# A change to a kernel

A Trainium2 kernel in raw Bass. Each change is traced through the code before it is run; then its result is given, and at the end why.

## The inputs

From the reference program:

~~~python
kernel_name = 'mk_decoder_preln_d2_seqx_r8_73dbb5'
~~~

The reference program's inputs, by name, type and shape:

~~~text
x: float32 [16, 56, 256]
ctx_2048: float32 [16, 1500, 256]
mask_BxSx4224_bf0: bool [16, 56, 528]
L0_attn_W_qkv: float32 [8192, 256]
L0_attn_W_z: float32 [4096, 256]
L0_attn_W_b: float32 [32, 256]
L0_attn_W_a: float32 [32, 256]
L0_attn_conv_w: float32 [8192, 4]
L0_attn_dt_bias: float32 [32]
L0_attn_A_log: float32 [32]
L0_attn_norm_w: float32 [128]
L0_attn_W_out: float32 [256, 4096]
L0_xattn_wq: float32 [256, 256]
L0_xattn_wk: float32 [256, 256]
L0_xattn_wv: float32 [256, 256]
L0_xattn_wo: float32 [256, 256]
L0_ffn_gate_w: float32 [8, 256]
L0_ffn_w1: float32 [8, 512, 256]
L0_ffn_w2: float32 [8, 256, 512]
L0_ffn_w3: float32 [8, 512, 256]
L1_attn_Wq: float32 [256, 256]
L1_attn_bq: float32 [256]
L1_attn_Wk: float32 [128, 256]
L1_attn_bk: float32 [128]
L1_attn_Wv: float32 [128, 256]
L1_attn_bv: float32 [128]
L1_attn_Wo: float32 [256, 256]
L1_attn_bo: float32 [256]
L1_attn_rand_matrix: float32 [8, 16]
L1_xattn_Wq: float32 [256, 2048]
L1_xattn_Wk: float32 [256, 512]
L1_xattn_Wv: float32 [256, 512]
L1_xattn_Wo: float32 [2048, 256]
L1_xattn_q_norm_w: float32 [128]
L1_xattn_k_norm_w: float32 [128]
L1_ffn_W_r: float32 [8, 256]
L1_ffn_b_r: float32 [8]
L1_ffn_W1: float32 [1024, 256]
L1_ffn_b1: float32 [1024]
L1_ffn_W2: float32 [256, 1024]
L1_ffn_b2: float32 [256]
L1_ffn_A1: float32 [8, 8, 256]
L1_ffn_B1: float32 [8, 1024, 8]
L1_ffn_A2: float32 [8, 8, 1024]
L1_ffn_B2: float32 [8, 256, 8]
~~~

## The kernel

This version passes the check below. Parts that the changes do not touch are left out, as marked.

~~~python
from collections import namedtuple
from contextlib import ExitStack
import numpy as np
import concourse.bass as bass
from concourse import mybir
F32 = mybir.dt.float32
F32R = mybir.dt.float32r
ALU = mybir.AluOpType
ACT = mybir.ActivationFunctionType
AX = mybir.AxisListType
BATCH, SEQ, HID = 16, 56, 256
PAIRS = BATCH // 2
PT = 2 * SEQ
TOK = BATCH * SEQ
HALF = TOK // 2
# ... lines 16 to 19 left out
NK, DK, NV, KC = 16, 128, 32, 4
# ... lines 21 to 24 left out
SYS = PAIRS * GV
UNITS = PAIRS * GV // 4
BLK = SEQ // 2
# ... lines 28 to 36 left out
AH, AHKV, AD = 16, 8, 16
AF = AD // 2
QKH = AH + AHKV
# ... lines 40 to 44 left out
def sb(nc, ctx, name, shape, dt=F32):
    return ctx.enter_context(nc.sbuf_tensor(f"{name}_sb", list(shape), dt))
# ... lines 47 to 52 left out
def sems(nc, ctx, tag, names, pairs="", slots=""):
# ... lines 54 to 58 left out
def load_constants(nc, k, t):
    with ExitStack() as ctx:
# ... lines 61 to 68 left out
        def _(pool):
            nc.gpsimd.memset(k.ones[:], 1.0).then_inc(s.filled, 1)
            nc.gpsimd.memset(k.minus_half[:], -0.5).then_inc(s.filled, 1)
            nc.gpsimd.memset(k.half[:], 0.5).then_inc(s.filled, 1)
# ... lines 73 to 82 left out
def layernorm(nc, k, tag, loads, early=(), keep=None):
    with ExitStack() as ctx:
# ... lines 85 to 93 left out
        def _(sp):
            for dst, src in loads:
                sp.dma_start(dst, src).then_inc(s.loaded, 16)
            for dst, src, landed in early:
                sp.dma_start(dst, src).then_inc(landed, 16)
            sp.wait_ge(s.loaded, 16 * len(loads))
        @block.vector
        def _(dve):
# ... lines 102 to 112 left out
            for b in (1, 3):
                dve.wait_ge(s.turned, b + 1)
                nc.vector.tensor_copy(k.xnT[:, b % CC, (b // CC) * HALF:(b // CC + 1) * HALF],
                                      ps[:, b, 0:HALF]).then_inc(s.copied, 1)
# ... lines 117 to 131 left out
        def _(act):
            for b in (0, 2):
                act.wait_ge(s.turned, b + 1)
                nc.scalar.copy(k.xnT[:, b % CC, (b // CC) * HALF:(b // CC + 1) * HALF],
                               ps[:, b, 0:HALF]).then_inc(s.copied, 1)
# ... lines 137 to 139 left out
def gdn_gates(nc, k, t, gdn):
    with ExitStack() as ctx:
# ... lines 142 to 156 left out
        s = sems(nc, ctx, "gg", "product expb onep a_ready absa expa lna rate dt_ready done")
        block = ctx.enter_context(nc.Block())
        psv = ps[0:PT, 0, :].rearrange("q (p n) -> q p n", p=PAIRS)
        @block.tensor
        def _(pe):
            for p in range(PAIRS):
                for c in range(CC):
                    last = nc.tensor.matmul(psv[:, p, :], k.xnT[:, c, p * PT:(p + 1) * PT], wba[:, c, :],
                                            start=(c == 0), stop=(c == CC - 1))
            last.then_inc(s.product, 1)
        @block.scalar
        def _(act):
            act.wait_ge(s.product, 1)
            nc.scalar.activation(exp_b[:], psv[:, :, 0:NV], ACT.Exp, scale=-1.0).then_inc(s.expb, 1)
            nc.scalar.activation(rate[:], rows[:, NV:2 * NV], ACT.Exp).then_inc(s.rate, 1)
            act.wait_ge(s.absa, 1)
            nc.scalar.activation(exp_a[:], absa[:], ACT.Exp, scale=-1.0).then_inc(s.expa, 1)
            act.wait_ge(s.expa, 1)
            nc.scalar.activation(ln_a[:], exp_a[:], ACT.Ln, bias=1.0).then_inc(s.lna, 1)
        @block.vector
        def _(dve):
            dve.wait_ge(s.expb, 1)
            nc.vector.tensor_tensor(a[:], psv[:, :, NV:2 * NV],
                                    rows[:, 0:NV].unsqueeze(1).broadcast_to([PT, PAIRS, NV]), ALU.add)\
                .then_inc(s.a_ready, 1)
            dve.wait_ge(s.a_ready, 1)
            nc.vector.scalar_tensor_tensor(out=absa[:], in0=a[:], scalar=-1.0, in1=a[:],
                                           op0=ALU.mult, op1=ALU.max).then_inc(s.absa, 1)
            dve.wait_ge(s.expb, 1)
            nc.vector.tensor_scalar_add(onep[:], exp_b[:], 1.0).then_inc(s.onep, 1)
            dve.wait_ge(s.onep, 1)
            nc.vector.reciprocal(k.beta[:], onep[:]).then_inc(s.done, 1)
            dve.wait_ge(s.lna, 1)
            nc.vector.scalar_tensor_tensor(out=dt[:], in0=a[:], scalar=0.0, in1=ln_a[:],
                                           op0=ALU.max, op1=ALU.add).then_inc(s.dt_ready, 1)
            dve.wait_ge(s.dt_ready, 1)
            dve.wait_ge(s.rate, 1)
            nc.vector.scalar_tensor_tensor(out=k.logdecay[:], in0=dt[:], scalar=-1.0,
                                           in1=rate[:].unsqueeze(1).broadcast_to([PT, PAIRS, NV]),
                                           op0=ALU.mult, op1=ALU.mult).then_inc(s.done, 1)
            dve.wait_ge(s.done, 2)
def gdn_project(nc, k, t, grp, s, ctx):
# ... lines 199 to 205 stand in the diff
    nk = sb(nc, ctx, "gp_nk", [PT, PAIRS])
    proj = pb(nc, ctx, "gp_proj", 4)
    psk = pb(nc, ctx, "gp_psk", 2)
    psv = pb(nc, ctx, "gp_psv", 2)
    block = ctx.enter_context(nc.Block())
# ... lines 211 to 216 stand in the diff
    @block.sync
    def _(sp):
        for h in range(1, GK):
            if h >= 2:
                sp.wait_ge(s.conv_done, 4 * (grp * GK + h - 1))
            sp.dma_start(w[h % 2][:], t["gdn_w"][grp * GK + h]).then_inc(s.w_in[h % 2], 16)
    @block.tensor
    def _(pe):
# ... lines 225 to 234 stand in the diff
            pe.wait_ge(s.squared, 2 * n + which + 1)
            pe.wait_ge(s.v_done, 4 * n)
            for p in range(PAIRS):
                last = nc.tensor.matmul(psv[0:PT, 1, which * PAIRS + p:which * PAIRS + p + 1],
                                        sq[:, which, p * PT:(p + 1) * PT], k.ones[:, 0:1],
                                        start=True, stop=True)
            if which == 1:
                last.then_inc(s.ssq, 1)
        def products(h, n, quads):
            for gp in quads:
                pe.wait_ge(s.gm_done, 4 * n + (gp - 1 if gp >= 2 else 0))
                for e in range(2):
                    p = 2 * gp + e
                    last = nc.tensor.matmul(psk[0:PT, gp % 2, e * 2 * PT:(e + 1) * 2 * PT],
                                            conv[:, h % 2, 0, p * PT:(p + 1) * PT],
                                            conv[:, h % 2, 0:2, p * PT:(p + 1) * PT], start=True, stop=True)
                last.then_inc(s.kq_done, 1)
        def turn_values(h, n, tiles):
            for q in tiles:
                pe.wait_ge(s.conv_done, 4 * n + 3 + q // 2)
                if q == 1:
                    pe.wait_ge(s.nsq_ready, n + 1)
                pe.wait_ge(s.v_done, 4 * n + (q - 1 if q >= 2 else 0))
                for e in range(HPAIRS):
                    p = (q % 2) * HPAIRS + e
                    last = nc.tensor.transpose(psv[0:PT, q % 2, e * 128:(e + 1) * 128],
                                               conv[:, h % 2, 2 + q // 2, p * PT:(p + 1) * PT], k.ident[:])
                last.then_inc(s.v_turned[h % 2], 1)
        for new, old, n in heads():
            for part in range(4):
                for e in range(2):
                    if new is not None:
                        project(new, n, 2 * part + e)
                    if old is not None and part == 0:
                        norms(old, n - 1, e)
                if old is not None:
                    if part < 2:
                        products(old, n - 1, (2 * part, 2 * part + 1))
                    else:
                        turn_values(old, n - 1, (2 * part - 4, 2 * part - 3))
    @block.scalar
    def _(act):
        for h in range(GK):
            n = grp * GK + h
            if h >= 2:
                act.wait_ge(s.kq_done, 4 * (n - 1))
# ... lines 281 to 306 stand in the diff
            dve.wait_ge(s.roots, 2 * n)
            nc.vector.tensor_scalar_max(nsq[:], psv[0:PT, 1, 0:2 * PAIRS].rearrange("q (w p) -> q w p", w=2),
                                        1e-24).then_inc(s.nsq_ready, 1)
            dve.wait_ge(s.nsq_ready, n + 1)
            nc.vector.reciprocal(k.rnk2[:, h, :], nsq[:, 0, :]).then_inc(s.rnk2, 1)
        def mask(h, n, quads):
            for gp in quads:
                dve.wait_ge(s.kq_done, 4 * n + gp + 1)
                nc.vector.tensor_tensor(k.gmtt[:, h * PAIRS * 2 * PT:(h + 1) * PAIRS * 2 * PT]
                                        .rearrange("q (p w) -> q p w", p=PAIRS)[:, 2 * gp:2 * gp + 2, :],
                                        psk[0:PT, gp % 2, 0:4 * PT].rearrange("q (e w) -> q e w", e=2),
                                        k.kqmask[:].unsqueeze(1).broadcast_to([PT, 2, 2 * PT]),
                                        ALU.mult).then_inc(s.gm_done, 1)
        def values(h, n, tiles):
            dve.wait_ge(s.roots, 2 * n + 2)
            for q in tiles:
                dve.wait_ge(s.v_turned[h % 2], 4 * (grp * 2 + h // 2) + q + 1)
                nc.vector.tensor_tensor(k.v[:, h * VPK + q // 2, (q % 2) * HPAIRS:(q % 2 + 1) * HPAIRS, :],
# ... lines 325 to 332 stand in the diff
                    if part == 0:
                        norms(old, n - 1)
                    if part < 2:
                        mask(old, n - 1, (2 * part, 2 * part + 1))
                    else:
                        values(old, n - 1, (2 * part - 4, 2 * part - 3))
                if new is not None:
                    convolve(new, n, part)
    @block.gpsimd
    def _(pool):
        for new, old, n in heads():
            if old is not None:
                pool.wait_ge(s.nsq_ready, n)
                pool.wait_ge(s.v_done, 4 * (n - 1))
                nc.gpsimd.tensor_tensor(nk[:], nsq[:, 0, :], k.half[0:PT, 0:PAIRS], ALU.pow).then_inc(s.roots, 1)
                nc.gpsimd.tensor_tensor(k.rnq[:, old, :], nsq[:, 1, :], k.minus_half[0:PT, 0:PAIRS],
                                        ALU.pow).then_inc(s.roots, 1)
            if new is not None:
                pool.wait_ge(s.ssq, n)
                for which in range(2):
                    pool.wait_ge(s.conv_done, 4 * n + which + 1)
                    nc.gpsimd.tensor_tensor(sq[:, which, :], conv[:, new % 2, which, :], conv[:, new % 2, which, :],
                                            ALU.mult).then_inc(s.squared, 1)
class ContextValues:
    SLOTS = 3
    def __init__(self, nc, k, t, s, ctx, tag, ps, first, tiles_before):
        self.nc, self.k, self.t, self.s, self.ps = nc, k, t, s, ps
        self.first, self.first_piece, self.before = *first, tiles_before
        self.w = sb(nc, ctx, f"{tag}_wv", [128, CC, XKV * XD])
        self.raw = sb(nc, ctx, f"{tag}_vraw", [128, self.SLOTS, CC, 256])
        self.stage = sb(nc, ctx, f"{tag}_vstage", [128, 2, XKV * XD])
    def load_weights(self, sp):
        sp.dma_start(self.w[:], self.t["x_wv"]).then_inc(self.s.v_w, 16)
    def load(self, act, y):
        if y >= self.SLOTS:
            act.wait_ge(self.s.v_ps, self.before + 2 * (y - self.SLOTS + 1))
        act.dma_start(self.raw[:, y % self.SLOTS], self.t["c_pieces"][self.first_piece + y]).then_inc(self.s.v_raw[y % self.SLOTS], 16)
    def product(self, pe, x, uses_before):
        y = x // 2
        slot = y % self.SLOTS
        if x % 2 == 0:
            pe.wait_ge(self.s.v_raw[slot], uses_before * 16 + 16 * (y // self.SLOTS + 1))
        if x >= 2:
            pe.wait_ge(self.s.v_staged, self.before + x - 1)
        for c in range(CC):
            last = self.nc.tensor.matmul(self.ps[:, x % 2, :], self.raw[:, slot, c, x % 2 * KT:x % 2 * KT + 128],
                                         self.w[:, c, :], start=(c == 0), stop=(c == CC - 1))
        last.then_inc(self.s.v_ps, 1)
    def evict(self, act, x, tiles):
# ... lines 382 to 384 left out
        self.nc.scalar.copy(self.stage[:, x % 2, :], self.ps[:, x % 2, :]).then_inc(self.s.v_staged, 1)
# ... lines 386 to 393 left out
def gdn_systems_and_solve(nc, k, t, grp, s, ctx):
# ... lines 395 to 398 left out
    prod = sb(nc, ctx, "gv_prod", [2 * SYS, 2, BLK, BLK])
# ... lines 400 to 412 left out
    def return_systems(eng, half):
        eng.wait_ge(s.t_out[half], 16 * (grp + 1))
        eng.wait_ge(s.zeroed, grp + 1)
        for b in range(2):
            r0 = half * SEQ + b * BLK
            eng.dma_start(k.tt[r0:r0 + BLK, :, r0:r0 + BLK],
                          k.scratch_t[half, b].rearrange("m r c -> r m c")).then_inc(s.t_in, 16)
    @block.sync
    def _(sp):
# ... lines 422 to 424 left out
        for part in range(4):
# ... lines 426 to 428 left out
            for half in range(2):
                for b in range(2):
                    r0 = half * SEQ + b * BLK
                    sp.dma_start(k.scratch_a[half, b, m].rearrange("m r c -> r m c"),
                                 k.apt[r0:r0 + BLK, 0, m, r0:r0 + BLK]).then_inc(s.a_out, 16)
        sp.wait_ge(s.a_out, 256 * (grp + 1))
        for half in range(2):
            sp.dma_start(flat(asys[half * SYS:(half + 1) * SYS]),
                         k.scratch_a[half].rearrange("b m r c -> m b (r c)")).then_inc(s.a_in, 16)
        sp.wait_ge(s.z, upto(PAIRS - 1))
        sp.dma_start(wz, t["gdn_wz"][grp][:, :, 512:1024]).then_inc(s.wz_in, 16)
        sp.wait_ge(s.solved, (BLK - 1) * (grp + 1))
        for half in range(2):
            sp.dma_start(k.scratch_t[half].rearrange("b m r c -> m b (r c)"),
                         flat(tsys[half * SYS:(half + 1) * SYS])).then_inc(s.t_out[half], 16)
        return_systems(sp, 0)
    @block.gpsimd
    def _(pool):
# ... lines 447 to 452 left out
        nc.gpsimd.memset(tsys[:], 0.0).then_inc(s.t_zero, 1)
        pool.wait_ge(s.t_zero, 2 * grp + 1)
# ... lines 455 to 457 left out
        nc.gpsimd.tensor_tensor(flat(tsys[:])[:, :, 0:BLK * BLK:BLK + 1], ones, ones, ALU.mult).then_inc(s.t_zero, 1)
        nc.gpsimd.memset(k.gmtt[:], 0.0).then_inc(s.zeroed, 1)
        made.finish(pool, TILES)
        pool.wait_ge(s.t_in, 64 * (grp + 1))
    @block.tensor
    def _(pe):
# ... lines 464 to 472 left out
        for q in range(2):
            pe.wait_ge(s.wz_in, 32 * grp + 16 * (q + 1))
            for p in range(PAIRS):
# ... lines 476 to 478 left out
                for c in range(CC):
                    last = nc.tensor.matmul(ps[0:PT, u % 2, :], k.xnT[:, c, p * PT:(p + 1) * PT], wz[:, c, :],
# ... lines 481 to 485 left out
    def _(act):
        for y in range(made.SLOTS):
            made.load(act, y)
        act.wait_ge(s.lead, 3 * grp + 2)
# ... lines 490 to 505 left out
    def _(dve):
        nc.vector.memset(dec[0][:, :, 0:1], 1.0).then_inc(s.lead, 1)
        nc.vector.memset(dec[1][:, :, 0:1], 1.0).then_inc(s.lead, 1)
        nc.vector.tensor_tensor(cs[:].rearrange("q p (h e) -> q p h e", e=VPK),
                                k.beta[:, :, bass.ds(grp * GV, GV)].rearrange("q p (h e) -> q p h e", e=VPK),
                                k.rnk2[:].rearrange("q h p -> q p h").unsqueeze(3)
                                .broadcast_to([PT, PAIRS, GK, VPK]), ALU.mult).then_inc(s.lead, 1)
        with dve.Fori(0, PAIRS) as p:
            for j in range(2):
                dve.wait_ge(s.lead, 3 * grp + 3)
# ... lines 516 to 526 left out
        dve.wait_ge(s.a_in, 32 * (grp + 1))
        nc.vector.tensor_copy(aturn, asys[:].rearrange("m b j c -> m b c j")).then_inc(s.a_turned, 1)
        dve.wait_ge(s.t_zero, 2 * grp + 2)
        dve.wait_ge(s.a_turned, grp + 1)
        for c in range(1, BLK):
            if c > 1:
                dve.wait_ge(s.solved, (BLK - 1) * grp + c - 1)
            nc.vector.tensor_tensor(prod[:, :, 0:c, 0:c], tsys[:, :, 0:c, 0:c],
                                    aturn[:, :, c, 0:c].unsqueeze(2).broadcast_to([2 * SYS, 2, c, c]),
                                    ALU.mult).then_inc(s.prod, 1)
            dve.wait_ge(s.prod, (BLK - 1) * grp + c)
            nc.vector.tensor_reduce(tsys[:, :, 0:c, c], prod[:, :, 0:c, 0:c], AX.X, ALU.add)\
                .then_inc(s.solved, 1)
def gdn_output(nc, k, t, grp, s, ctx):
# ... lines 541 to 557 left out
    Y, R, W, O, T, OUT = (0, 1), (2, 3), 4, 5, 6, 7
# ... lines 559 to 633 left out
    def _(act):
        for i in range(UNITS + 6):
            u = i
            if u < UNITS:
# ... lines 638 to 640 left out
                nc.scalar.copy(y[:, u % 3, :], ps[0:PT, Y[u % 2], :]).then_inc(s.y_ready, 1)
# ... lines 642 to 646 left out
            if u == 0:
                act.wait_ge(s.wo_in, 16 * grp + 16)
                nc.scalar.mul(wo[:], wo[:], k.normw[:]).then_inc(s.wo_scaled, 1)
            u = i - 5
            if 0 <= u < UNITS:
# ... lines 652 to 654 left out
                nc.scalar.copy(ogT[:, u % 2, :], ps[:, T, 0:4 * PT]).then_inc(s.ogT, 1)
# ... lines 656 to 682 left out
                nc.vector.tensor_tensor(w[:], ps[0:PT, W, :], y[:, u % 3, :], ALU.add).then_inc(s.w_ready, 1)
            u = i - 3
            if 0 <= u < UNITS:
                dve.wait_ge(s.osq, upto(u))
                dve.wait_ge(s.mean, upto(u - 1))
                nc.vector.tensor_reduce(ssq[:], quad(osq[:]), AX.X, ALU.add).then_inc(s.ssq_o, 1)
                dve.wait_ge(s.ogn, upto(u - 1))
                nc.vector.tensor_tensor(og[:], ps[0:PT, O, :], k.gate[:, u, :], ALU.mult).then_inc(s.og, 1)
            u = i - 6
            if 0 <= u < UNITS and u % 2:
                p = u // 2
                dve.wait_ge(s.out, upto(u))
                nc.vector.tensor_tensor(k.x[:, p, :], k.x[:, p, :], ps[0:PT, OUT, 0:HID], ALU.add)\
                    .then_inc(s.added, 1)
    @block.gpsimd
    def _(pool):
        pool.wait_ge(s.rq, 2 * grp + 2)
        for i in range(UNITS + 6):
            u = i - 3
            if 0 <= u < UNITS:
                p, q, m = unit(u)
                pool.wait_ge(s.ssq_o, upto(u))
                nc.gpsimd.tensor_tensor(mean[:], ssq[:], rq2[:, p, q * 4:q * 4 + 4], ALU.mult).then_inc(s.mean, 1)
                pool.wait_ge(s.mean, upto(u))
                nc.gpsimd.tensor_tensor(eps[:], mean[:], k.eps6[0:PT, 0:4], ALU.add).then_inc(s.eps, 1)
                pool.wait_ge(s.eps, upto(u))
                nc.gpsimd.tensor_tensor(root[:], eps[:], k.minus_half[0:PT, 0:4], ALU.pow).then_inc(s.root, 1)
                pool.wait_ge(s.root, upto(u))
                nc.gpsimd.tensor_tensor(fac[:], root[:], rq[:, p, q * 4:q * 4 + 4], ALU.mult).then_inc(s.fac, 1)
                pool.wait_ge(s.fac, upto(u))
                pool.wait_ge(s.og, upto(u))
                pool.wait_ge(s.turned, upto(u - 1))
                nc.gpsimd.tensor_tensor(quad(ogn[:]), quad(og[:]), fac[:].unsqueeze(2).broadcast_to([PT, 4, 128]),
                                        ALU.mult).then_inc(s.ogn, 1)
        pool.wait_ge(s.w_in[0], 32 * grp + 48)
def gated_delta_rule(nc, k, t):
    with ExitStack() as ctx:
        k.beta = sb(nc, ctx, "beta", [PT, PAIRS, NV])
        k.logdecay = sb(nc, ctx, "logdecay", [PT, PAIRS, NV])
        k.after = sb(nc, ctx, "after", [PT, PT])
        k.upto = sb(nc, ctx, "upto", [PT, PT])
        k.kqmask = sb(nc, ctx, "kqmask", [PT, 2 * PT])
# ... lines 725 to 731 stand in the diff
        k.v = sb(nc, ctx, "values", [PT, GV, PAIRS, 128])
        k.gmtt = sb(nc, ctx, "gmtt", [PT, GK * PAIRS * 2 * PT])
        k.tt = k.gmtt[:].rearrange("q (m w) -> q m w", w=PT)
        k.apt = sb(nc, ctx, "apt", [PT, 2, SYS, PT])
        k.rnk2 = sb(nc, ctx, "rnk2", [PT, GK, PAIRS])
        k.rnq = sb(nc, ctx, "rnq", [PT, GK, PAIRS])
        k.scratch_a = nc.dram_tensor("scratch_a", [2, 2, SYS, BLK, BLK], F32, kind="Internal").ap()
        k.scratch_t = nc.dram_tensor("scratch_t", [2, 2, SYS, BLK, BLK], F32, kind="Internal").ap()
        with nc.Fori(0, GROUPS) as grp:
            with ExitStack() as inner:
                gdn_project(nc, k, t, grp, s, inner)
            with ExitStack() as both:
                k.gate = sb(nc, both, "gates", [PT, UNITS, 512])
                for part in (gdn_systems_and_solve, gdn_output):
                    with ExitStack() as inner:
                        part(nc, k, t, grp, s, inner)
def context_loads(k, t, p):
    for e in range(2):
        yield k.kvT[:, p % 2, e], t["c_ctxT"][2 * p + e][:, :, 0:CTX], k.ca.t_in[p % 2]
    for e in range(2):
        yield k.kv[:, p % 2, e], t["c_ctx"][2 * p + e], k.ca.n_in[p % 2]
def context_projections(nc, k, t):
    with ExitStack() as ctx:
        wq = sb(nc, ctx, "cp_wq", [128, CC, HID])
        wk = sb(nc, ctx, "cp_wk", [128, CC, HID])
        wv = sb(nc, ctx, "cp_wv", [128, CC, HID])
        layernorm(nc, k, "ln1", [(wq[:], t["c_wq"]), (wk[:], t["c_wk"]), (wv[:], t["c_wv"]), (k.wo[:], t["c_wo"])],
                  early=[load for p in range(2) for load in context_loads(k, t, p)])
        ps = pb(nc, ctx, "cp_ps", 8)
        s = sems(nc, ctx, "cp", "product even odd padded")
        block = ctx.enter_context(nc.Block())
        @block.gpsimd
        def _(pool):
            nc.gpsimd.memset(k.qP[:, :, :, SEQ:], 0.0).then_inc(s.padded, 1)
            pool.wait_ge(s.padded, 1)
        @block.tensor
        def _(pe):
            for n in range(16):
                if n >= 8:
                    pe.wait_ge((s.even, s.odd)[n % 2], (n - 8) // 2 + 1)
                if n < 8:
                    w, f, half = (wq, wk)[n // 4], n // 2 % 2, n % 2
                    for c in range(CC):
                        last = nc.tensor.matmul(ps[:, n, 0:HALF], w[:, c, f * 128:(f + 1) * 128],
                                                k.xnT[:, c, half * HALF:(half + 1) * HALF],
                                                start=(c == 0), stop=(c == CC - 1))
                else:
                    for e in range(2):
                        b = 2 * (n - 8) + e
                        for c in range(CC):
                            last = nc.tensor.matmul(ps[0:SEQ, n % 8, e * HID:(e + 1) * HID],
                                                    k.xnT[:, c, b * SEQ:(b + 1) * SEQ], wv[:, c, :],
                                                    start=(c == 0), stop=(c == CC - 1))
                last.then_inc(s.product, 1)
        def evacuate(eng, n, copy, scaled):
            eng.wait_ge(s.product, n + 1)
            done = (s.even, s.odd)[n % 2]
            if n < 4:
                f, half = n // 2, n % 2
                scaled(k.qP[:, f, half * PAIRS:(half + 1) * PAIRS, 0:SEQ],
                       ps[:, n, 0:HALF].rearrange("d (b n) -> d b n", n=SEQ), 1 / 16).then_inc(done, 1)
            elif n < 8:
                copy(k.knT[:, n // 2 % 2, n % 2 * HALF:(n % 2 + 1) * HALF], ps[:, n, 0:HALF]).then_inc(done, 1)
            else:
                copy(k.vnew[:, 2 * (n - 8):2 * (n - 8) + 2, :].rearrange("q b d -> q (b d)"),
                     ps[0:SEQ, n % 8, :]).then_inc(done, 1)
        @block.scalar
        def _(act):
            for n in range(0, 16, 2):
                evacuate(act, n, nc.scalar.copy, nc.scalar.mul)
# ... lines 802 to 805 left out
def context_softmax(nc, k, t):
    KEYS = CTX + SEQ
# ... lines 808 to 811 left out
    with ExitStack() as ctx:
# ... lines 813 to 829 left out
        def _(sp):
            for p in range(2, PAIRS):
                loads = list(context_loads(k, t, p))
                sp.wait_ge(s.scored, p - 1)
                for dst, src, landed in loads[0:2]:
                    sp.dma_start(dst, src).then_inc(landed, 16)
                sp.wait_ge(s.pv, p - 1)
                for dst, src, landed in loads[2:4]:
                    sp.dma_start(dst, src).then_inc(landed, 16)
        @block.tensor
        def _(pe):
            def scores(p, spans):
                if 0 in spans:
                    pe.wait_ge(k.ca.t_in[p % 2], 32 * (p // 2) + 32)
# ... lines 844 to 850 left out
                if 3 in spans:
                    for c in range(CC):
                        for e in range(2):
                            b = 2 * p + e
                            last = nc.tensor.matmul(ps_s[e * 64:(e + 1) * 64, 3, SPAN - SEQ:SPAN], k.qP[:, c, b, :],
                                                    k.knT[:, c, b * SEQ:(b + 1) * SEQ],
                                                    start=(c == 0), stop=(c == CC - 1))
                    last.then_inc(s.scored, 1)
            def turn_probs(p, rounds):
                for r in rounds:
# ... lines 861 to 863 left out
                    for i in range(r * QT, min(r * QT + QT, NT)):
                        n = KT if i < NKT else SEQ
# ... lines 866 to 868 left out
            def values(p):
# ... lines 870 to 873 left out
                for i in range(NT):
                    for e in range(2):
                        n = KT if i < NKT else SEQ
# ... lines 877 to 908 left out
        def copy_probs(eng, copy, p, r, copied):
            tiles = range(r * QT, min(r * QT + QT, NT))
            n = KT if tiles[0] < NKT else SEQ
            eng.wait_ge(s.turned, 4 * p + r + 1)
            copy(pT[0:n, tiles[0]:tiles[-1] + 1, :].rearrange("q i n -> q (i n)"),
                 ps_t[0:n, r % 2, 0:len(tiles) * 128]).then_inc(copied, 1)
        @block.scalar
        def _(act):
            for i in range(PAIRS + 1):
                new, old, older = present(i)
                if old is not None:
                    for r in (0, 2):
                        copy_probs(act, nc.scalar.copy, old, r, s.act_copied)
# ... lines 922 to 929 left out
        def _(dve):
            for i in range(PAIRS + 2):
# ... lines 932 to 934 left out
                if older is not None:
                    dve.wait_ge(s.o_turned, older + 1)
                    nc.vector.tensor_copy(oT[:].rearrange("d c (e n) -> d c e n", e=2),
                                          ps_x[:, 0, 0:HID].rearrange("d (c e n) -> d c e n", c=CC, e=2)[:, :, :, 0:SEQ])\
# ... lines 939 to 978 left out
def context_attention(nc, k, t):
    with ExitStack() as ctx:
        k.qP = sb(nc, ctx, "ca_qP", [128, CC, BATCH, 64])
        k.knT = sb(nc, ctx, "ca_knT", [128, CC, TOK])
        k.vnew = sb(nc, ctx, "ca_vnew", [SEQ, BATCH, HID])
# ... lines 984 to 986 left out
        k.ca = sems(nc, ctx, "ca", "", pairs="t_in n_in")
        context_projections(nc, k, t)
        context_softmax(nc, k, t)
def route(nc, k, tag, norm_tag, weight, bias, experts=8, loads=(), awaited=None,
          pool_work=None, act_work=None, keep=None):
    N = PAIRS * experts
    with ExitStack() as ctx:
        w = sb(nc, ctx, f"{tag}_w", [128, CC, experts])
        earlier = sb(nc, ctx, f"{tag}_earlier", [PT, experts * experts])
# ... lines 996 to 1005 left out
        before = sb(nc, ctx, f"{tag}_before", [PT, N, experts])
# ... lines 1007 to 1017 left out
        def _(sp):
            for dst, src, loaded in loads:
                sp.dma_start(dst, src).then_inc(loaded, 16)
# ... lines 1021 to 1025 left out
        def _(pe):
            for p in range(PAIRS):
                for c in range(CC):
                    last = nc.tensor.matmul(ps[0:PT, 0, p * experts:(p + 1) * experts],
                                            k.xnT[:, c, p * PT:(p + 1) * PT], w[:, c, :],
# ... lines 1031 to 1039 left out
        def _(dve):
# ... lines 1041 to 1047 left out
            raw = ps[0:PT, 0, 0:N].rearrange("q (p e) -> q p e", p=PAIRS)
            if bias is None:
                step(nc.vector.tensor_copy(logit[:], raw))
            else:
                step(nc.vector.tensor_tensor(logit[:], raw, brow[:].unsqueeze(1)
# ... lines 1053 to 1076 left out
def routed_experts(nc, k, t, s, plan):
# ... lines 1078 to 1082 left out
    with ExitStack() as ctx:
# ... lines 1084 to 1087 left out
        before = sb(nc, ctx, "es_before", [128, E0, E0])
# ... lines 1089 to 1189 left out
        def _(act):
# ... lines 1191 to 1194 left out
            for n in range(ETILES + 1):
# ... lines 1196 to 1202 left out
                if 0 <= i < ETILES:
# ... lines 1204 to 1206 left out
                    nc.scalar.copy(res[:, i % 3, :], down[:, i % 2, 0:HID]).then_inc(s.evicted, 1)
# ... lines 1208 to 1317 left out
def routed_swiglu(nc, k, t):
    with ExitStack() as ctx:
# ... lines 1320 to 1334 left out
        def second_copy(act):
            nc.scalar.copy(k.xn[:, 1, :, 0:HID], k.xn[:, 0, :, 0:HID]).then_inc(s.copied, 1)
            act.wait_ge(s.plan_in, 16)
            nc.scalar.copy(k.xn[:, :, :, HID], ids).then_inc(s.copied, 1)
# ... lines 1339 to 1343 left out
def feature_products(nc, k, t):
# ... lines 1345 to 1350 left out
    with ExitStack() as ctx:
# ... lines 1352 to 1369 left out
        layernorm(nc, k, "ln3", [(dst[:], t[name]) for dst, name in (
# ... lines 1371 to 1377 left out
        def _(sp):
            for dst, name in ((k.wo, "f_wo"), (k.bo, "f_bo")):
                sp.dma_start(dst[:], t[name]).then_inc(s.loaded, 16)
# ... lines 1381 to 1383 left out
        def _(pe):
            for p in range(PAIRS):
                for c in range(CC):
                    last = nc.tensor.matmul(ps[0:PT, p, :], k.xnT[:, c, p * PT:(p + 1) * PT], w[:, c, :],
# ... lines 1388 to 1414 left out
        def _(act):
# ... lines 1416 to 1421 left out
            for p in range(PAIRS):
# ... lines 1423 to 1425 left out
                nc.scalar.copy(rotT[:, p % 2, :], ps[:, p % 2, 0:3 * PT]).then_inc(s.copied, 1)
# ... lines 1427 to 1430 left out
        def _(dve):
# ... lines 1432 to 1458 left out
            for p in range(PAIRS):
                dve.wait_ge(s.feat, p + 1)
                prod = ps[0:PT, 4 + p % 4, 0:QKH * AF].rearrange("q (h f) -> q h f", f=AF)
                at = arg[:, p * QKH:(p + 1) * QKH, :]
                nc.vector.tensor_copy(at[:, :, 0:AF], prod).then_inc(s.argued, 1)
                nc.vector.tensor_scalar_add(at[:, :, AF:], prod, float(np.pi / 2)).then_inc(s.argued, 1)
# ... lines 1465 to 1472 left out
def feature_mix(nc, k, t):
    QN, KN = AH * AD, AHKV * AD
    with ExitStack() as ctx:
        prod = sb(nc, ctx, "fm_prod", [PT, 2, AH, AHKV, AD])
# ... lines 1477 to 1483 left out
        TILES = BATCH * NKT - FIRST
        made = ContextValues(nc, k, t, k.fv, ctx, "fm", ps_v, (FIRST, FIRST // 2), PRODUCT_TILES)
        s = sems(nc, ctx, "fm", "prod scored prod2 mixed out back turned copied")
        block = ctx.enter_context(nc.Block())
        @block.gpsimd
        def _(pool):
            for p in range(PAIRS):
# ... lines 1491 to 1493 left out
                nc.gpsimd.tensor_tensor(prod[:, p % 2], feat[:, 0:AH, :].unsqueeze(2)
                                        .broadcast_to([PT, AH, AHKV, AD]),
                                        feat[:, AH:, :].unsqueeze(1).broadcast_to([PT, AH, AHKV, AD]),
                                        ALU.mult).then_inc(s.prod, 1)
        @block.vector
        def _(dve):
            for p in range(PAIRS):
                dve.wait_ge(s.prod, p + 1)
                nc.vector.tensor_reduce(score[:, p % 2], prod[:, p % 2], AX.X, ALU.add).then_inc(s.scored, 1)
# ... lines 1503 to 1510 left out
        def _(sp):
            made.load_weights(sp)
            for p in range(PAIRS):
                sp.wait_ge(s.mixed, p + 1)
                for e in range(2):
                    sp.dma_start(k.scratch_f[2 * p + e].rearrange("h t d -> t h d"),
                                 mixed[e * SEQ:(e + 1) * SEQ, p]).then_inc(s.out, 16)
            sp.wait_ge(s.out, 16 * BATCH)
            flat = k.scratch_f.rearrange("b h t d -> (b h t d)").rearrange("(p q n) -> q p n", q=PT, n=HID)
            sp.dma_start(again[:], flat).then_inc(s.back, 16)
        @block.tensor
        def _(pe):
# ... lines 1523 to 1525 left out
            pe.wait_ge(s.back, 16)
# ... lines 1527 to 1533 left out
        def _(act):
# ... lines 1535 to 1539 left out
            for b in range(4):
                act.wait_ge(s.turned, b + 1)
                nc.scalar.mul(k.oT[:, b % CC, (b // CC) * HALF:(b // CC + 1) * HALF], ps[:, b, 0:HALF],
                              2.0 / AD).then_inc(s.copied, 1)
def feature_attention(nc, k, t):
    with ExitStack() as ctx:
# ... lines 1546 to 1550 left out
        k.scratch_f = nc.dram_tensor("scratch_f", [BATCH, AH, SEQ, AD], F32, kind="Internal").ap()
# ... lines 1552 to 1555 left out
def split_piece(nc, k, pool, pre, n, slot):
    pool.wait_ge(pre.raw_in, 16 * n + 16)
    nc.gpsimd.tensor_tensor(k.piece[:, slot, 0], k.raw[:], k.ones[:, 0:1].unsqueeze(2)
                            .broadcast_to([128, CC, KS]), ALU.mult).then_inc(pre.split, 1)
    pool.wait_ge(pre.split, 2 * n + 1)
    nc.gpsimd.tensor_tensor(k.piece[:, slot, 1], k.raw[:], k.piece[:, slot, 0], ALU.subtract)\
        .then_inc(pre.split, 1)
def grouped_queries(nc, k, t, pre):
    QUADS = PAIRS * XKV
    with ExitStack() as ctx:
# ... lines 1566 to 1574 left out
        qT = sb(nc, ctx, "gq_qT", [128, 2, 2, XH, SEQ])
# ... lines 1576 to 1583 left out
        def _(sp):
            sp.dma_start(k.raw[:], t["x_ctxT"][0]).then_inc(pre.raw_in, 16)
            sp.dma_start(wraw[:], t["x_wk"]).then_inc(pre.w_in, 16)
            sp.wait_ge(pre.split, 2)
            sp.dma_start(k.raw[:], t["x_ctxT"][1]).then_inc(pre.raw_in, 16)
# ... lines 1589 to 1594 left out
        def _(pe):
            for u in range(QUADS + 2):
                if u < QUADS:
# ... lines 1598 to 1600 left out
                    for c in range(CC):
                        last = nc.tensor.matmul(ps[0:PT, u % 4, :], k.xnT[:, c, p * PT:(p + 1) * PT],
# ... lines 1603 to 1614 left out
        def _(act):
            act.wait_ge(s.weight, 1)
            for u in range(QUADS + 2):
                if u == QUADS // 4:
                    act.wait_ge(pre.w_in, 16)
                    nc.scalar.copy(k.wk_split[:, 0], wraw[:]).then_inc(pre.w_high, 1)
# ... lines 1621 to 1626 left out
                if v >= 0:
# ... lines 1628 to 1631 left out
                    nc.scalar.mul(qT[:, p % 2, :, g * 4:(g + 1) * 4, :].rearrange("d j h n -> d h j n"),
# ... lines 1633 to 1667 left out
def grouped_softmax(nc, k, t, pre):
# ... lines 1669 to 1675 left out
    with ExitStack() as ctx:
# ... lines 1677 to 1681 left out
        qraw = sb(nc, ctx, "gx_qraw", [128, XH, SEQ])
        qhalf = sb(nc, ctx, "gx_qhalf", [128, 2, 2, XH, SEQ], F32R)
# ... lines 1684 to 1762 left out
        def pairs(eng, task):
            def run(i, tasks, lacking=LACKING):
                before = [TURNS // 2 * i + (NKT // 2 - x) for x in lacking]
                for kind, e, n, bank, uses in tasks:
                    if isinstance(uses, tuple):
                        uses = [before[b] + uses[b] for b in range(2)]
                    elif uses is not None:
                        uses = before[bank] + uses
                    task(i, kind, e, n, bank, uses)
# ... lines 1772 to 1785 left out
        def _(sp):
            def load(n):
                sp.wait_ge(pre.split, 2 * n)
                sp.dma_start(k.raw[:], t["x_ctxT"][n]).then_inc(pre.raw_in, 16)
# ... lines 1790 to 1824 left out
        def _(pe):
# ... lines 1826 to 1836 left out
            def turn_keys(tile, count, bank, use):
                pe.wait_ge(s.k_normed, count + 1)
                pe.wait_ge(copied[bank], use)
                for g in range(XKV):
                    last = nc.tensor.transpose(ps_t[:, bank, g * KT:(g + 1) * KT],
                                               kn[:, tile % 2, g * 128:(g + 1) * 128], k.ident[0:KT, 0:KT])
                last.then_inc(turned[bank], 1)
            def task(i, kind, e, n, bank, use):
# ... lines 1845 to 1858 left out
                elif kind == "turn_keys":
                    slot, count = key_tile(i, e, n)
                    turn_keys(n, count, bank, use)
# ... lines 1862 to 1865 left out
                elif kind == "turn_probs":
                    if n == 0:
                        pe.wait_ge(s.probn, step + 1)
                    pe.wait_ge(copied[bank], use)
                    for x in range(QT):
                        last = nc.tensor.transpose(ps_t[0:KT, bank, x * PT:(x + 1) * PT],
                                                   prob[:, e % 2, (n * QT + x) * KT:(n * QT + x + 1) * KT],
                                                   k.ident[0:PT, 0:PT])
                    last.then_inc(turned[bank], 1)
                elif kind in ("early_values", "late_values"):
# ... lines 1876 to 1881 left out
                    pe.wait_ge(copied[bank], use[bank] - 1 if early else use[bank])
                    pe.wait_ge(copied[1 - bank], use[1 - bank])
# ... lines 1884 to 1901 left out
        def copy_keys(eng, copy, slot, tile, bank, use):
            eng.wait_ge(turned[bank], use + 1)
            copy(kT[:, slot, :, tile * KT:(tile + 1) * KT],
                 ps_t[:, bank, 0:XKV * KT].rearrange("d (g n) -> d g n", g=XKV)).then_inc(copied[bank], 1)
        def copy_probs(eng, copy, e, r, bank, use):
            eng.wait_ge(turned[bank], use + 1)
            copy(pT[:, r * QT:(r + 1) * QT, e % 2, :], ps_t[0:KT, bank, 0:QT * PT].rearrange("q (x n) -> q x n", n=PT))\
                .then_inc(copied[bank], 1)
        @block.scalar
        def _(act):
# ... lines 1912 to 1916 left out
            def task(i, kind, e, n, bank, use):
# ... lines 1918 to 1928 left out
                elif kind == "turn_keys":
                    copy_keys(act, nc.scalar.copy, key_tile(i, e, n)[0], n, bank, use)
                elif kind == "turn_probs" and not dve_copies(n):
                    copy_probs(act, nc.scalar.copy, e, n, bank, use)
                elif kind == "late_values":
# ... lines 1934 to 1936 left out
                    nc.scalar.copy(oT[:, 2 * h:2 * h + 4, j * SEQ:(j + 1) * SEQ],
                                   ps_o[:, 0, 0:2 * PT].rearrange("d (h n) -> d h n", h=4)).then_inc(s.stored, 1)
            def high_keys(slot, count, group, step, copies):
# ... lines 1940 to 1944 left out
                nc.scalar.copy(khalf[:, group % 2, 0], kT[:, slot, group]).then_inc(s.k_high, 1)
            for tile in range(NKT):
                square(tile, tile, tile < 2)
                if tile and (tile - 1) % 2 == 0:
                    copy_keys(act, nc.scalar.copy, 0, tile - 1, 0, (tile - 1) // 2)
# ... lines 1950 to 1952 left out
        def _(pool):
# ... lines 1954 to 1957 left out
            def task(i, kind, e, n, bank, use):
# ... lines 1959 to 1974 left out
            def halve_queries(batch, slot, used):
# ... lines 1976 to 1978 left out
                nc.gpsimd.tensor_tensor(qhalf[:, slot, 0], qraw[:], k.ones[:, 0:1].unsqueeze(2)
                                        .broadcast_to([128, XH, SEQ]), ALU.mult).then_inc(s.q_high, 1)
# ... lines 1981 to 1991 left out
        def _(dve):
# ... lines 1993 to 2003 left out
            def task(i, kind, e, n, bank, use):
# ... lines 2005 to 2020 left out
                elif kind == "turn_probs" and dve_copies(n):
                    copy_probs(dve, nc.vector.tensor_copy, e, n, bank, use)
# ... lines 2023 to 2033 left out
def grouped_attention(nc, k, t):
    k.scratch_q = nc.dram_tensor("scratch_q", [PAIRS, 128, 2, XH, SEQ], F32, kind="Internal").ap()
    with ExitStack() as ctx:
        k.wk_split = sb(nc, ctx, "ga_wk", [128, 2, CC, XKV * XD], F32R)
        k.raw = sb(nc, ctx, "ga_raw", [128, CC, KS])
# ... lines 2039 to 2042 left out
def lora_slots(nc, k, a1):
    ER = E1 * R1
    with ExitStack() as ctx:
# ... lines 2046 to 2049 left out
        s = sems(nc, ctx, "ls", "product onehot chosen weight scaled zeroed masked turned copied low summed")
# ... lines 2051 to 2053 left out
        def _(pool):
            nc.gpsimd.memset(z[:], 0.0).then_inc(s.zeroed, 1)
        @block.tensor
        def _(pe):
            for p in range(PAIRS):
                for c in range(CC):
                    last = nc.tensor.matmul(psv[:, p, :], k.xnT[:, c, p * PT:(p + 1) * PT], a1[:, c, :],
                                            start=(c == 0), stop=(c == CC - 1))
            last.then_inc(s.product, 1)
            for m in range(2):
                for half in range(2):
                    pe.wait_ge(s.masked, 2 * PAIRS + 1 if m else PAIRS)
                    for e in range(HPAIRS):
                        last = nc.tensor.transpose(pt[:, 2 * m + half, e * PT:(e + 1) * PT],
                                                   z[:, m, half * HPAIRS + e, :], k.ident[0:PT, 0:PT])
                    last.then_inc(s.turned, 1)
        @block.scalar
        def _(act):
            for n in range(4):
                act.wait_ge(s.turned, n + 1)
                nc.scalar.copy(k.zs[:, 0, n // 2, (n % 2) * HALF:(n % 2 + 1) * HALF], pt[:, n, 0:HALF])\
                    .then_inc(s.copied, 1)
        @block.vector
        def _(dve):
# ... lines 2078 to 2087 left out
            dve.wait_ge(s.zeroed, 1)
# ... lines 2089 to 2097 left out
            for n in range(4):
                dve.wait_ge(s.copied, n + 1)
                cols = slice((n % 2) * HALF, (n % 2 + 1) * HALF)
                nc.vector.tensor_tensor(k.zs[:, 1, n // 2, cols], pt[:, n, 0:HALF], k.zs[:, 0, n // 2, cols],
                                        ALU.subtract).then_inc(s.low, 1)
def lora_mlp(nc, k, w1s, b1xs, b1, w2a2, b2x, b2):
    FT = F1 // 128
    ER = E1 * R1
    with ExitStack() as ctx:
# ... lines 2107 to 2113 left out
        s = sems(nc, ctx, "lm", "upped differed based changed first_gelued gelued downed weighed parted zeroed summed turned copied last added")
        block = ctx.enter_context(nc.Block())
        N = 2 * FT
        base = sb(nc, ctx, "lm_base", [128, 2, HALF])
        both = sb(nc, ctx, "lm_both", [128, 2, HALF])
        @block.gpsimd
        def _(pool):
            nc.gpsimd.memset(z2[:], 0.0).then_inc(s.zeroed, 1)
        @block.tensor
        def _(pe):
            for n in range(N):
                f, half = n // 2, n % 2
                cols = slice(half * HALF, (half + 1) * HALF)
# ... lines 2127 to 2131 left out
                for x, (weight, values) in enumerate(terms):
                    last = nc.tensor.matmul(up[:, n % 2, 0:HALF], weight, values, start=(x == 0),
# ... lines 2134 to 2137 left out
                for x, (a, b) in enumerate(SPLIT_TERMS):
                    last = nc.tensor.matmul(up[:, 2 + n % 2, 0:HALF], b1xs[:, a, f * 128:(f + 1) * 128],
# ... lines 2140 to 2151 left out
            for half in range(2):
                pe.wait_ge(s.summed, (half + 1) * HPAIRS)
                for e in range(HPAIRS):
                    last = nc.tensor.transpose(pt[:, half, e * PT:(e + 1) * PT], z2[:, half * HPAIRS + e, :],
# ... lines 2156 to 2164 left out
        def _(act):
            for n in range(N + 1):
                if n < N:
                    f, half = n // 2, n % 2
                    act.wait_ge(s.based, n + 1)
                    nc.scalar.activation(hT[:, 0, f, half * HALF:(half + 1) * HALF], base[:, n % 2],
                                         ACT.Gelu_apprx_tanh, bias=b1[:, f:f + 1]).then_inc(s.first_gelued, 1)
                if n:
                    f, half = (n - 1) // 2, (n - 1) % 2
                    act.wait_ge(s.changed, n)
                    nc.scalar.activation(hT[:, 1, f, half * HALF:(half + 1) * HALF], both[:, (n - 1) % 2],
                                         ACT.Gelu_apprx_tanh, bias=b1[:, f:f + 1]).then_inc(s.gelued, 1)
            for half in range(2):
                act.wait_ge(s.turned, half + 1)
                nc.scalar.copy(z2T[:, half * HALF:(half + 1) * HALF], pt[:, half, 0:HALF]).then_inc(s.copied, 1)
        @block.vector
        def _(dve):
# ... lines 2182 to 2184 left out
            for n in range(N):
# ... lines 2186 to 2188 left out
                nc.vector.tensor_copy(base[:, n % 2], up[:, n % 2, 0:HALF]).then_inc(s.based, 1)
# ... lines 2190 to 2193 left out
                nc.vector.tensor_tensor(both[:, n % 2], up[:, 2 + n % 2, 0:HALF], base[:, n % 2], ALU.add)\
                    .then_inc(s.changed, 1)
            dve.wait_ge(s.zeroed, 1)
# ... lines 2197 to 2217 left out
def routed_lora(nc, k, t):
    with ExitStack() as ctx:
# ... lines 2220 to 2241 left out
        to_split = ((k.xs, k.xnT), (w1s, w1), (b1xs, b1x))
        def high_parts(act):
            for parts, src in to_split:
                if src is w1:
                    act.wait_ge(s.loaded, 16 * len(operands))
                nc.scalar.copy(parts[:, 0], src[:]).then_inc(s.high, 1)
        def low_parts(pool):
            for n, (parts, src) in enumerate(to_split):
                pool.wait_ge(s.high, n + 1)
                nc.gpsimd.tensor_tensor(parts[:, 1], src[:], parts[:, 0], ALU.subtract).then_inc(s.low, 1)
            pool.wait_ge(s.low, len(to_split))
        route(nc, k, "r1", "ln5", t["r1_w"], t["r1_b"], loads=[(dst[:], t[name], s.loaded) for dst, name in operands],
# ... lines 2254 to 2257 left out
def decoder(nc, t, out, stages=range(6)):
    with ExitStack() as ctx:
        k = Shared()
        k.x = sb(nc, ctx, "x", [PT, PAIRS, HID])
        k.xnT = sb(nc, ctx, "xnT", [128, CC, TOK])
# ... lines 2263 to 2266 left out
        k.half = sb(nc, ctx, "half", [128, 8])
        k.values_hbm = nc.dram_tensor("values_hbm", [BATCH * NKT, 128, XKV * XD], F32, kind="Internal").ap()
# ... lines 2269 to 2274 left out
def lay_out(**inputs):
# ... lines 2276 to 2298 left out
    same = (r // SEQ) == (c // SEQ)
# ... lines 2300 to 2303 left out
    ctxT = np.zeros((BATCH, 128, CC, CTX + 6), np.float32)
    ctxT[..., 0:CTX] = a["ctx_2048"].reshape(BATCH, CTX, CC, 128).transpose(0, 3, 2, 1)
    o["c_ctxT"] = ctxT
    o["c_pieces"] = f(np.stack([ctxT[:, :, :, y * 2 * KT:y * 2 * KT + 256] for y in range(NKT // 2)], axis=1)
                      .reshape(BATCH * NKT // 2, 128, CC, 256))
    nat = np.zeros((BATCH, 128, NKT, HID), np.float32)
    nat[:, 0:KT] = a["ctx_2048"].reshape(BATCH, NKT, KT, HID).transpose(0, 2, 1, 3)
# ... lines 2311 to 2318 left out
    after = np.zeros((128, 128))
# ... lines 2320 to 2333 left out
    ang = np.arange(SEQ, dtype=np.float32)[:, None] * inv[None, :]
# ... lines 2335 to 2347 left out
    o["x_ctxT"] = f(a["ctx_2048"].reshape(BATCH * NKS, KS, CC, 128).transpose(0, 3, 2, 1))
# ... lines 2349 to 2359 left out
def kernel(**inputs):
# ... lines 2361 to 2369 left out
    return r.results[0]["out"].reshape(BATCH, SEQ, HID)
~~~

## The check

Each version is built for the chip and then run in the instruction-level simulator with its race detector on. The run must end, and the outputs must be finite and agree with the reference within bounds. A version can fail by a data race, a semaphore race, a deadlock, NaN or inf, wrong values, a read of memory that it has not written, or a refusal by the build. The simulator fills memory that was never written with NaN and refuses most reads of bytes that still belong to an earlier tile.

## Change 1, to the kernel above

~~~diff
--- before.py
+++ after.py
@@ -199,7 +199,6 @@
     W = 4 * CC * 128 + 4 * KC
     other = sb(nc, ctx, "gp_w", [128, W])
     w = (k.shared, other)
-    raw = sb(nc, ctx, "gp_raw", [128, 4, BATCH, KC - 1 + SEQ])
     conv = sb(nc, ctx, "gp_conv", [128, 2, 4, TOK])
     sq = sb(nc, ctx, "gp_sq", [128, 2, TOK])
     nsq = sb(nc, ctx, "gp_nsq", [PT, 2, PAIRS])
@@ -211,6 +210,7 @@
     wt = [w[j][:, 0:4 * CC * 128].rearrange("c (i k n) -> c i k n", i=4, k=CC) for j in range(2)]
     wc = [w[j][:, 4 * CC * 128:].rearrange("c (i k) -> c i k", i=4) for j in range(2)]
     STEPS = 4 * (KC - 2)
+    by_seq = lambda bank: bank.rearrange("c (b t) -> c b t", t=64)[:, :, 0:SEQ]
     def heads():
         for h in range(GK + 1):
             yield (h if h < GK else None), (h - 1 if h else None), grp * GK + h
@@ -225,10 +225,12 @@
         def project(h, n, q):
             if q == 0:
                 pe.wait_ge(s.w_in[h % 2], 16 * (grp * 2 + h // 2) + 16)
-            pe.wait_ge(s.evac, 8 * n + (q - 3 if q >= 4 else 0))
+            if q % 2 == 0:
+                pe.wait_ge(s.conv_done, 4 * n + (q // 2 - 1 if q >= 4 else q // 2 - 2 if h else 0))
             for c in range(CC):
-                last = nc.tensor.matmul(proj[:, q % 4, 0:HALF], wt[h % 2][:, q // 2, c, :],
-                                        k.xnT[:, c, (q % 2) * HALF:(q % 2 + 1) * HALF],
+                last = nc.tensor.matmul(by_seq(proj[:, q % 4, :]), wt[h % 2][:, q // 2, c, :],
+                                        k.xnT[:, c, (q % 2) * HALF:(q % 2 + 1) * HALF]
+                                        .rearrange("c (b t) -> c b t", t=SEQ),
                                         start=(c == 0), stop=(c == CC - 1))
             last.then_inc(s.projected, 1)
         def norms(h, n, which):
@@ -281,26 +283,24 @@
             for q in range(8):
                 tile, half = q // 2, q % 2
                 act.wait_ge(s.projected, 8 * n + q + 1)
-                if h:
-                    act.wait_ge(s.conv_done, 4 * (n - 1) + tile + 1)
                 if q == 4 and h >= 2:
                     act.wait_ge(s.v_turned[h % 2], 4 * (grp * 2 + h // 2))
-                src = proj[:, q % 4, 0:HALF]
-                nc.scalar.copy(raw[:, tile, half * PAIRS:(half + 1) * PAIRS, KC - 1:],
-                               src.rearrange("c (b t) -> c b t", t=SEQ))
-                nc.scalar.mul(conv[:, h % 2, tile, half * HALF:(half + 1) * HALF], src,
+                nc.scalar.mul(conv[:, h % 2, tile, half * HALF:(half + 1) * HALF]
+                              .rearrange("c (b t) -> c b t", t=SEQ), by_seq(proj[:, q % 4, :]),
                               wc[h % 2][:, tile, KC - 1:KC]).then_inc(s.evac, 1)
     @block.vector
     def _(dve):
         def convolve(h, n, tile):
             dve.wait_ge(s.evac, 8 * n + 2 * tile + 2)
             dst = conv[:, h % 2, tile, :].rearrange("c (b t) -> c b t", t=SEQ)
+            raw = proj[:, tile % 2 * 2:tile % 2 * 2 + 2, :].rearrange("c e (b t) -> c (e b) t", t=64)
             for tap in range(KC - 1):
                 if tap:
                     dve.wait_ge(s.conv_step, STEPS * n + 2 * tile + tap)
                 done = s.conv_done if tap == KC - 2 else s.conv_step
-                nc.vector.scalar_tensor_tensor(out=dst, in0=raw[:, tile, :, tap:tap + SEQ],
-                                               scalar=wc[h % 2][:, tile, tap:tap + 1], in1=dst,
+                back = KC - 1 - tap
+                nc.vector.scalar_tensor_tensor(out=dst[:, :, back:], in0=raw[:, :, 0:SEQ - back],
+                                               scalar=wc[h % 2][:, tile, tap:tap + 1], in1=dst[:, :, back:],
                                                op0=ALU.mult, op1=ALU.add).then_inc(done, 1)
         def norms(h, n):
             dve.wait_ge(s.ssq, n + 1)
@@ -325,8 +325,6 @@
                                         psv[0:PT, q % 2, :].rearrange("q (p d) -> q p d", p=HPAIRS),
                                         nk[:, (q % 2) * HPAIRS:(q % 2 + 1) * HPAIRS].unsqueeze(2)
                                         .broadcast_to([PT, HPAIRS, 128]), ALU.mult).then_inc(s.v_done, 1)
-        nc.vector.memset(raw[:, :, :, 0:KC - 1], 0.0).then_inc(s.padded, 1)
-        dve.wait_ge(s.padded, grp + 1)
         for new, old, n in heads():
             for part in range(4):
                 if old is not None:
@@ -725,7 +723,7 @@
         k.normw = sb(nc, ctx, "normw", [128, 1])
         k.shared = sb(nc, ctx, "shared", [128, 4 * CC * 128 + 4 * KC])
         s = sems(nc, ctx, "gdn", "evac projected squared v_done ssq gm_done kq_done conv_done nsq_ready "
-                 "conv_step padded roots rnk2 lead a_out a_in a_turned solved t_in t_zero zeroed prod "
+                 "conv_step roots rnk2 lead a_out a_in a_turned solved t_in t_zero zeroed prod "
                  "wz_in wo_in v_w v_ps v_staged silu z y_ready d_ready y r r_ready w w_ready o og osq ogn ogT turned out added "
                  "wo_scaled ssq_o mean eps root fac rq", pairs="w_in v_turned emm u_ready dec_ready apt v_out t_out", slots="v_raw")
         gdn_gates(nc, k, t, s)
~~~

### Trace

1. The hunks, in order.
- Hunk 1 deletes `raw`, the padded SBUF copy of the projection.
- Hunk 2 adds `by_seq`, a view of a PSUM bank as 8 runs of 64 words cut to 56.
- Hunk 3 (PE `project`): the wait moves from `s.evac` to `s.conv_done` and runs on even q only. The output goes through `by_seq` into `proj` bank q % 4, and the moving operand is split by sequence.
- Hunk 4: ACT loses its `conv_done` wait and its copy into `raw`, and keeps the `mul` into `conv`. DVE `convolve` takes its taps from two `proj` banks.
- Hunk 5 removes the memset of the padding and the wait on `padded`.
- Hunk 6 removes `padded` from the semaphore list.

2. Shapes. SEQ = 56, BATCH = 16, HALF = 448 = 8 × 56. A bank holds 512 fp32 = 8 × 64, so `by_seq(proj[:, q % 4, :])` is [128, 8, 56] with step 64 and stays in one bank. The moving side is 448 contiguous columns viewed as [128, 8, 56]. The Trainium skill's PSUM page limits one matmul output to one bank of 512 fp32, and this one writes 448 words there. Legal, though strided.

3. Do the taps read the right words? For tile 1, `proj[:, 2:4, :]` becomes `c (e b) t`: the step of e is 512 and that of b is 64 with count 8, so the two merge into 16 runs of step 64. Unit q = 2·tile + half lies in bank q % 4 = 2·(tile % 2) + half, so tiles 0 and 2 use banks 0 and 1, and tiles 1 and 3 use banks 2 and 3. With KC = 4, tap 0 has back = 3: outputs 3..55 add w0·x[t−3] from columns 0..52. Tap 2 has back = 1, outputs 1..55, columns 0..54. The padded form added zeros to the outputs skipped here. The arithmetic is the same, and columns 56..63, which no matmul writes, are never read.

4. Operand legality. `scalar_tensor_tensor` has `in0` in PSUM, `in1` and the pointer scalar in SBUF, and its output in SBUF. VectorE may take one tensor input from PSUM, so this holds. The ACT `mul` reads PSUM and writes fp32 SBUF. Both are allowed.

5. Is `raw` or `padded` still used? The name `raw` in `convolve` is now a local view. The waits on `padded` in this function left with the memset, and `context_projections` has a semaphore namespace of its own. Closed.

6. Does ACT still need the removed `conv_done` wait? It protected `raw` from the next head's copy. The `conv` slot h % 2 is protected by `kq_done >= 4 * (n - 1)` for the first tiles and `v_turned` from q = 4 on. Products of head h−2 come after the norms, which wait on `squared`, so the pool's reads of tiles 0 and 1 are covered as well. Nothing is lost here.

7. What now protects a `proj` bank? Formerly ACT was its only reader, so `evac` sufficed. Now DVE reads it through three taps, and the bank is free only at that tile's `conv_done`. `convolve` gives one `conv_done` per tile, at the last tap, so four per head. Before head n starts, the full count is 4n.

8. The new wait by hand: `4 * n + (q // 2 - 1 if q >= 4 else q // 2 - 2 if h else 0)`.
- q = 4: tile 0 of the same head used banks 0 and 1. Needed 4n + 1, given 4n + 1.
- q = 6: tile 1 used banks 2 and 3. Needed 4n + 2, given 4n + 2.
- q = 0, h = 0: given 4n, everything before.
- q = 0, h = 1: tile 2 of the preceding head used banks 0 and 1. Needed 4(n − 1) + 3 = 4n − 1, given 4n − 2.
- q = 2, h = 1: tile 3 used banks 2 and 3. Needed 4n, given 4n − 1.
With grp = 0 and n = 1, q = 0 asks for 2 where 3 is needed, and q = 2 asks for 3 where 4 is needed. Both are one tile short.

9. Can another PE wait supply the missing order? Head 0's q = 6 already waited for `conv_done` 2, so at head 1's q = 0 the new wait adds nothing. In that first iteration `old` is None, so no norms, products or `turn_values` lie between q = 7 of head 0 and q = 0 of head 1. The remaining wait, `w_in[1]`, is met by a load that for h = 1 waits on no convolution. Odd q has no wait of its own, so bank 1 is exposed too.

10. Do later heads get more? At h = 2 the PE first runs `turn_values` for head 0, whose last wait is `v_done >= 4n' + 2`. DVE signals that in part 2 before it runs `convolve(new, 2)`, so it says nothing of tile 2. The weight load for h waits for 4(n − 1), the end of head h−2. Short again. The norms of the old head come only after q = 0 has been issued, so they cannot order it.

11. Is the overlap real in time? After `conv_done` reaches 2, DVE goes on to tile 2: three dependent passes over nearly 900 elements each, roughly a microsecond a pass. PE in that time issues q = 6 and 7 (448 columns, CC = 2 each) and then q = 0 with `start=True` into bank 0. DVE still reads banks 0 and 1. The Trainium skill's PSUM page says that a TensorE write and a VectorE read of one bank × quadrant collide without arbitration, and the engines keep no mutual order without a semaphore.

12. Deadlock, briefly. q = 6 waits for tile 1, whose DVE turn follows `mask(old, (2, 3))`; the PE products for that mask were issued in part 1. No cycle appears.

13. Weighing. Shapes, taps and operand rules hold. The wait on `proj` is one tile short for every head after the first of a group, so PE overwrites banks that DVE still has to read, with no ordering by any semaphore. Wrong values could follow, but the unordered access is met first. The forecast is a data race on the `proj` banks, first at head 1, q = 0.

Verdict before the run: it fails with a data race (chance of passing: 4 in 100).

### Result

The version failed with a data race.

~~~text
PsumBankConflict: PSUM bank conflict (core 0): PE WRITE(gp_proj) and the earlier Activation READ(gp_proj) both use PSUM bank 0, partitions 0-31, and nothing orders them: the earlier instruction is Activation instruction #11 and engine PE is only synchronized with Activation instructions through #10.
Prior Instruction I-792 : ACT Activation wait:S[gdn_projected]>=R[Activation_tmp_789] out=[dt.float32@gp_conv_sb_set+1792:[[7168, 128], [1, 448]]] in=[dt.float32@gp_proj_set:[[2048, 128], [64, 8], [1, 56]], 0, dt.float32@shared_sb_set+1035:[[1040, 128], [1, 1]], 0] func=ActivationFunctionType.Identity  update:S[gdn_evac]++1
Current Instruction I-400 :  PE Matmult wait:S[gdn_conv_done]>=R[PE_tmp_397] out=[dt.float32@gp_proj_set:[[2048, 128], [64, 8], [1, 56]]] in=[dt.float32@xnT_sb_set:[[1792, 128], [1, 448]], dt.float32@gp_w_sb_set:[[1040, 128], [1, 128]]] start_tensor_calc=True stop_tensor_calc=False tile_size=(128, 128) tile_position=(0, 0) 
~~~

## Trying a fix

Steps 8 and 9 found this: I-400, PE's write for head 1, q = 0, asks for `conv_done` 2, covering Activation through #10. I-792, #11, is head 0's q = 4 read. The branch needs `q // 2 - 1`; DVE's `evac` wait then covers ACT too.

~~~diff
--- before.py
+++ after.py
@@ -227,5 +227,5 @@
                 pe.wait_ge(s.w_in[h % 2], 16 * (grp * 2 + h // 2) + 16)
             if q % 2 == 0:
-                pe.wait_ge(s.conv_done, 4 * n + (q // 2 - 1 if q >= 4 else q // 2 - 2 if h else 0))
+                pe.wait_ge(s.conv_done, 4 * n + (q // 2 - 1 if q >= 4 or h else 0))
             for c in range(CC):
                 last = nc.tensor.matmul(by_seq(proj[:, q % 4, :]), wt[h % 2][:, q // 2, c, :],
~~~

For h > 0, q = 0 now asks for 4n - 1 and q = 2 for 4n, the last taps on banks 0, 1 and 2, 3. The later wait could close a cycle, but DVE finishes the preceding head using only PE work already issued, so none appears. A second fault hidden behind this one, in the strided views or the removed ACT wait, is the remaining risk; the printed counts speak for a pass. Chance of passing: 90 in 100.

The patched version passed the check.

The pass confirms, for the check, that 4n − 1 at q = 0 and 4n at q = 2 order the reused `proj` banks, and that no second fault or deadlock lay behind them; the patched version was not run on a chip. The patch cures the fault and adds no more order than the taps need. It gives up only the early write that raced. No printed line shows another place to mend.

## Why change 1 failed

The rule comes from the PSUM page of the Trainium skill: two engines on one PSUM bank and quadrant need an order between them. In the starting kernel the `evac` wait, with ACT as sole reader, protected the bank. A chip is exposed too: the hardware neither arbitrates nor stalls, and overwriting before the taps gives wrong numbers. Not run there.

The trace in hindsight. Step 8 decided it, and both of its shortfalls recount correctly. Step 9's search for another order also holds. The trace is incomplete on the pair: steps 11 and 13 name DVE's tap reads, while the message names ACT's `mul`, which the same short wait leaves unordered. The shortfall at q = 2 is the same fault, and the patched version mends both in one line. Its pass also settles, for the check, steps 3, 4, 6 and 12.

To carry over. When an SBUF copy is dropped and a second engine reads a PSUM bank directly, recount the producer's wait for each reuse of a bank, above all across the loop turn, and check that it covers the last read by every reader.
